# A change to a kernel

A Trainium2 kernel in raw Bass. Each change is traced through the code before it is run; then its result is given, and at the end why.

## The inputs

The reference program's inputs, by name, type and shape:

~~~text
x: float32 [1250, 512]
src: int32 [40000]
dst: int32 [40000]
edge_weight: float32 [40000]
L0_gnn_W_self: float32 [512, 512]
L0_gnn_W_neigh: float32 [512, 512]
L0_gnn_bias: float32 [512]
L0_gnn_gamma: float32 [512]
L0_gnn_beta: float32 [512]
L0_mix_Wq: float32 [512, 512]
L0_mix_bq: float32 [512]
L0_mix_Wk: float32 [512, 512]
L0_mix_bk: float32 [512]
L0_mix_Wv: float32 [512, 512]
L0_mix_bv: float32 [512]
L0_mix_Wo: float32 [512, 512]
L0_mix_bo: float32 [512]
L0_mix_W1: float32 [512, 256]
L0_mix_b1: float32 [256]
L0_mix_W2: float32 [256, 512]
L0_mix_b2: float32 [512]
L0_mix_g1: float32 [512]
L0_mix_be1: float32 [512]
L0_mix_g2: float32 [512]
L0_mix_be2: float32 [512]
L0_ffn_Wg: float32 [512, 16]
L0_ffn_bg: float32 [16]
L0_ffn_We: float32 [16, 512, 512]
L0_ffn_be: float32 [16, 512]
L1_gnn_W_conv: float32 [512, 128]
L1_gnn_b_conv: float32 [128]
L1_gnn_W_lin: float32 [128, 512]
L1_gnn_b_lin: float32 [512]
L1_mix_Wq: float32 [512, 512]
L1_mix_bq: float32 [512]
L1_mix_Wk: float32 [512, 512]
L1_mix_bk: float32 [512]
L1_mix_Wv: float32 [512, 512]
L1_mix_bv: float32 [512]
L1_mix_Wo: float32 [512, 512]
L1_mix_bo: float32 [512]
L1_mix_temperature: float32 [1]
L1_ffn_ln_g: float32 [512]
L1_ffn_ln_b: float32 [512]
L1_ffn_w_r: float32 [8, 512]
L1_ffn_b_r: float32 [8]
L1_ffn_W1: float32 [8, 512, 2048]
L1_ffn_b1: float32 [8, 2048]
L1_ffn_W2: float32 [8, 2048, 512]
L1_ffn_b2: float32 [8, 512]
~~~

## The kernel

This version passes the check below. Parts that the changes do not touch are left out, as marked.

~~~python
import math
from contextlib import ExitStack, contextmanager
import concourse.bass as bass
from concourse import mybir
ALU = mybir.AluOpType
ACT = mybir.ActivationFunctionType
F32 = mybir.dt.float32
F32R = mybir.dt.float32r
I32 = mybir.dt.int32
U32 = mybir.dt.uint32
BF16 = mybir.dt.bfloat16
AX_X = mybir.AxisListType.X
P = 128
D = 512
KD = D // P
NODES = 1250
NT = 125
T = NODES // NT
# ... lines 19 to 32 left out
PARTS = 3
ONE_HOT = T * BUCKET
CENTRE = ONE_HOT // 2
RING = 4
QUAD, DIGIT = 4, 6
# ... lines 38 to 41 left out
FULL = EDGES // P
REST = EDGES - FULL * P
DST = NB * BUCKET
BANKS = 4
# ... lines 46 to 60 left out
EXPERTS = 8
# ... lines 62 to 66 left out
class Steps:
    def __init__(self, engine, semaphore):
        self.engine, self.semaphore = engine, semaphore
        self.before, self.done, self.round, self.per_round = 0, 0, None, 0
    def count(self):
        if self.round is None:
            return self.before + self.done
        return self.round * self.per_round + (self.before + self.done)
    def step(self, instruction):
        instruction.then_inc(self.semaphore, 1)
        self.done += 1
    def settle(self):
        self.engine.wait_ge(self.semaphore, self.count())
    def link(self, instruction):
        self.step(instruction)
        self.settle()
    @contextmanager
    def rounds(self, n, per_round):
        self.before, self.done = self.before + self.done, 0
        with self.engine.Fori(0, n) as j:
            self.round, self.per_round = j, per_round
            yield j
            assert self.done == per_round, (self.done, per_round)
        self.before, self.done, self.round = self.before + n * per_round, 0, None
# ... lines 91 to 120 left out
def tile(a, t):
    return a[0:NT, t, :] if isinstance(t, int) else a[0:NT, bass.ds(t, 1), :].squeeze(1)
# ... lines 123 to 136 left out
    def sb(self, name, shape, dtype=F32):
        return self.stack.enter_context(self.nc.sbuf_tensor(self.prefix + name, shape, dtype))
# ... lines 139 to 153 left out
class Norm:
# ... lines 155 to 168 left out
    def variance(self, nc, steps, t=None):
        v = nc.vector
        mean, diff, var, std, rstd = (a[0:NT, :] if t is None else column(a, t)
                                      for a in (self.mean, self.diff, self.var, self.std, self.rstd))
        stats = self.stats[0:NT] if t is None else self.tile_stats(t)
        mean0, mean1, var0, var1 = ((stats[:, :, i] if t is None else stats[:, i:i + 1]) for i in (1, 4, 2, 5))
# ... lines 175 to 181 left out
        steps.engine.wait_ge(self.std_ready, 1 if t is None else t + 1)
# ... lines 183 to 187 left out
    def root(self, nc, act, t=None):
        act.wait_ge(self.var_ready, 1 if t is None else t + 1)
        std, var = (a[0:NT, :] if t is None else column(a, t) for a in (self.std, self.var))
        nc.scalar.activation(std, var, ACT.Sqrt).then_inc(self.std_ready, 1)
    def apply(self, nc, out, x, t):
        return nc.vector.tensor_scalar(out, x, column(self.mean, t), column(self.rstd, t),
                                       ALU.subtract, ALU.mult)
class Cut:
    def __init__(self, arena):
        self.arena, self.used = arena, 0
    def take(self, *shape):
        size = math.prod(shape)
        part = self.arena[:, self.used:self.used + size]
        self.used += size
        if len(shape) == 1:
            return part
        if len(shape) == 2:
            return part.rearrange("p (a b) -> p a b", a=shape[0])
        return part.rearrange("p (a b c) -> p a b c", a=shape[0], b=shape[1])
def twice(a):
    return a.unsqueeze(2).broadcast_to([a.shape[0], a.shape[1], 2])
class Positions:
    def __init__(self, nc, m, qkv, work, work2, turned, mixed_w, banks):
        cut = Cut(qkv[:].rearrange("p a t d -> p (a t d)"))
        self.hot = cut.take(NB * EP // 2).bitcast(BF16).rearrange("p (k n) -> p k n", k=BLOCKS)
        self.chosen = cut.take(BANKS, NB * BANK)
        self.same, self.from_own, self.from_bucket = (cut.take(CELL)[0:CELL] for _ in range(3))
        self.resume, self.upto, self.minus, self.prefix, self.over = (
            cut.take(QUARTERS, BLOCKS)[0:CELL] for _ in range(5))
        self.prefix_i = cut.take(QUARTERS, BLOCKS)[0:CELL].bitcast(I32)
        self.base_h = cut.take(QUARTERS * LOW)[0:CELL].bitcast(BF16).rearrange("p (q h k) -> p h q k", h=2, q=QUARTERS)
        self.base_rows = cut.take(QUARTERS * CELL // 2)[0:2 * LOW].bitcast(BF16)
        self.pick = cut.take(LOW // 2)[0:2 * LOW].bitcast(BF16)
        self.ident_h = cut.take(P // 2).bitcast(BF16)
        self.past = cut.take(QUARTERS, NG)[0:CELL]
        self.first_rows, self.first_row = cut.take(QUARTER)[0:CELL], cut.take(1)[0:CELL]
        self.part_h = cut.take(EP // 2).bitcast(BF16)
        self.groups, self.own_groups, self.groups_upto, self.last = (cut.take(QUARTERS)[0:CELL] for _ in range(4))
        self.groups_i = cut.take(QUARTERS)[0:CELL].bitcast(I32)
        self.table, self.end_row = cut.take(NG)[0:1], cut.take(QUARTERS, QUARTER)[0:1]
        self.quads = cut.take(NG // QUAD)[0:1]
        self.slots_i, self.words_i = cut.take(WORDS * WORD)[0:1].bitcast(I32), cut.take(WORDS)[0:1].bitcast(I32)
        self.numbers = cut.take(NG)[0:CELL]
        self.own_last = cut.take(QUARTERS, QUARTER)[0:CELL]
        assert cut.used <= 3 * T * D
        pieces = []
        for buffer in (work[:].rearrange("p u d -> p (u d)"), work2[:].rearrange("p u d -> p (u d)"),
                       turned[:].rearrange("p u k n -> p (u k n)")):
# ... lines 236 to 243 left out
        self.before, self.ones = m.sb("before_h", [P, P], BF16), m.sb("ones_h", [P, P], BF16)
# ... lines 245 to 255 left out
        names = ("padded dst_loaded loaded made filled zeroed hot_made counted cumulated negated totalled prefixed grouped offset "
                 "lasted past_made tabled base_made turned rowed picked placed taken slots_made chain")
        self.s = {n: m.sem("po_" + n) for n in names.split()}
    def load(self, sp, A, g):
        s = self.s
        for to, name, arrived in ((self.dst_i, "dst", s["dst_loaded"]), (self.src_i, "src", s["loaded"]),
                                  (self.weight, "edge_weight", s["loaded"])):
            sp.dma_start(to[:, 0:FULL], A[name][0:FULL * P].rearrange("(p e) -> p e", e=FULL)).then_inc(arrived, 16)
            if name == "dst":
                sp.wait_ge(s["padded"], 3)
            sp.dma_start(to[0:REST, FULL:FULL + 1], A[name][FULL * P:EDGES].rearrange("(p e) -> p e", e=1)).then_inc(arrived, 16)
# ... lines 267 to 309 left out
    def scatter(self, nc, pool, g):
        s = self.s
        pool.wait_ge(s["filled"], 16)
        for i, (n, first, last) in enumerate(UNITS):
            pool.wait_ge(s["slots_made"], i + 1)
            for e in range(n * SECTION + first * BANK, min(n * SECTION + last * BANK, FULL + 1)):
                rows = P if e < FULL else REST
                nc.gpsimd.indirect_dma_start(
                    g.sorted_edges, bass.IndirectOffsetOnAxis(ap=self.edge_slot[0:rows, e:e + 1], axis=0),
                    self.records[0:rows, e, :], None).then_inc(g.scattered, 16)
# ... lines 320 to 389 left out
        both = [CELL, QUARTERS, QUARTER]
# ... lines 391 to 432 left out
    def row_bases(self, nc, act):
        act.wait_ge(self.s["turned"], 1)
        nc.scalar.copy(self.base_rows, self.ps_base).then_inc(self.s["rowed"], 1)
    def count(self, pe, g):
# ... lines 437 to 460 left out
        last.then_inc(s["turned"], 1)
# ... lines 462 to 464 left out
        for i, (n, first, last) in enumerate(UNITS):
            if n > 1:
                pe.wait_ge(s["taken"], n)
            for j in range(first, last):
                bank = self.ps[0:P, n % 2, j, 0:NB * BANK]
                own = self.pick[:, n * BANKS + j:n * BANKS + j + 1]
                pe.matmul(bank, self.before[0:P, 0:P], self.hot[0:P, n * BANKS + j], start=True, stop=False)
                placed = pe.matmul(bank, own.broadcast_to([2 * LOW, P]), self.base_rows, start=False, stop=True)
# ... lines 473 to 480 left out
class Shared:
    def __init__(self, nc, stack):
        m = Memory(nc, stack)
        self.x, self.xn = None, m.sb("xn_rows", [P, T, D])
        self.ones, self.ident = m.sb("ones", [P, P]), m.sb("ident", [P, P])
        self.before, self.iota = m.sb("before", [P, P]), m.sb("iota", [P, ONE_HOT])
# ... lines 487 to 498 left out
        self.own = nc.dram_tensor("own", (NODES, D), F32).ap()
# ... lines 500 to 506 left out
def flow_attention(nc, A, g, arena):
    with ExitStack() as stack:
        m = Memory(nc, stack, "fa_")
        beta = m.sb("beta", [P, D])
        cut = Cut(arena)
        qkv = cut.take(3, T, D)
        q, k, v_ = (qkv[:, i] for i in range(3))
        work, work2, wo, w1, w2, mixed_w = (cut.take(*shape) for shape in (
            (2, D), (2, D), (KD, D), (KD, 2 * P), (2, D), (KD, D)))
        kv_t, k_sum, q_sum, b2 = cut.take(KD, P), cut.take(D), cut.take(D), cut.take(D)
# ... lines 517 to 527 stand in the diff
        sink, source = m.sb("sink", [P, T, HEADS]), m.sb("source", [P, T, HEADS])
        to_sink, to_source = m.sb("to_sink", [P, T, HEADS]), m.sb("to_source", [P, T, HEADS])
        share, e_sum = m.sb("share", [P, T, HEADS]), m.sb("e_sum", [P, HEADS])
        n1, n2, n3 = Norm(m, "n1"), Norm(m, "n2"), Norm(m, "n3")
        banks = m.psum("banks", [P, 8, D])
        ps_t = banks[:, 0:2, :]
        ps_a, ps_b, ps_c, ps_k, ps_q = (banks[:, i, :] for i in range(2, 7))
        ps_e = banks[:, 7, 0:HEADS]
        positions = Positions(nc, m, qkv, work, work2, turned, mixed_w, banks[:])
        lift = m.sb("lift", [P, T])
        names = ("weights lifted normed in_ready turned_out turned_ready q_done k_done v_done q_out k_out v_out q_ready k_ready "
# ... lines 539 to 541 left out
                 "tabled d_in d_turned d_ready d_done d_out f_in f_turned f_ready h_done h_ready f_done f_out chain")
# ... lines 543 to 545 left out
        late_turned, late_bank = k[:, 0:2, 0:KD * NT], banks[:, 7, 0:KD * NT]
        late_outputs = (ps_k, ps_q)
        def out(ps, t_rows=NT):
            return ps[0:NT, :]
        @block.sync
        def _(sp):
# ... lines 552 to 558 stand in the diff
            load_matrix(sp, w1, A["L0_mix_W1"], s["weights"])
            load_matrix(sp, w2, A["L0_mix_W2"], s["weights"])
            sp.dma_start(b1[:], A["L0_mix_b1"].rearrange("(k p) -> p k", p=P), allow_slow_non_contiguous=True).then_inc(s["weights"], 16)
            sp.wait_ge(s["weights"], 16 * 17)
            sp.wait_ge(g.x_loaded, 32)
            sp.wait_ge(s["v_done"], T + 2)
# ... lines 565 to 567 left out
            load_row(sp, rows["bq"], A["L0_gnn_bias"], s["late_weights"])
# ... lines 569 to 573 left out
            for t in range(T):
                for i, to in enumerate((g.neighbour, g.own)):
                    sp.wait_ge(s["side_copied"], 2 * t + i + 1)
                    for cut in ROW_CUTS:
                        sp.dma_start(to[tile_rows(cut, t)], side_out[cut, 2 * (t % 2) + i, :]).then_inc(s[f"side_stored{t % 2}"], 16)
# ... lines 579 to 589 left out
        def _(dve):
# ... lines 591 to 605 left out
            positions.ranks(nc, dve, c, [len(UNITS) - 1])
            for t in range(T):
                dve.wait_ge(s["normed"], t + 1)
                c.step(v.bn_stats(tile(n2.stats, t), tile(g.xn, t)))
            c.settle()
            n2.variance(nc, c)
# ... lines 612 to 620 stand in the diff
            def add_to_sums(t):
                for name, of, total in (("q", q, q_sum), ("k", k, k_sum)):
                    dve.wait_ge(s[name + "_ready"], t + 1)
                    if t > 1:
                        dve.wait_ge(s[name + "_summed"], t - 1)
                    v.tensor_tensor(total[r, :], tile(of, 0) if t == 1 else total[r, :], tile(of, t),
# ... lines 627 to 630 left out
            v.tensor_tensor(b2, b2, beta[:], ALU.add).then_inc(s["tabled"], 1)
            dve.wait_ge(s["tabled"], 1)
            for t in range(T):
# ... lines 634 to 641 left out
                add_bias("v", ps_c, v_, t)
            def softened(ps):
                c.step(v.tensor_scalar(ps[r, :], ps[r, :], FLOW_EPS, None, ALU.add))
            def dots(sink_to, source_to):
                with c.rounds(T // 2, 8) as j:
                    for u in range(2):
                        t = j * 2 + u
                        for buf, a, b_, to in ((work, q, ps_k, sink_to), (work2, k, ps_q, source_to)):
                            c.step(v.scalar_tensor_tensor(buf[r, u, :], tile(a, t), FLOW_EPS, b_[r, :], ALU.add, ALU.mult))
                    c.settle()
                    for u in range(2):
                        t = j * 2 + u
                        for buf, to in ((work, sink_to), (work2, source_to)):
                            c.step(v.reduce_sum(tile(to, t), heads(buf[r, u, :]), AX_X))
# ... lines 656 to 668 left out
            with c.rounds(T // 2, 0) as j:
                for u in range(2):
                    t = j * 2 + u
                    dve.wait_ge(s["scaled_used"], t + 1)
                    v.tensor_tensor(heads(work[r, u, :]), heads(tile(q, t)), over_head(tile(sink, t)),
# ... lines 674 to 685 left out
            with c.rounds(T // 2, 0) as j:
                for u in range(2):
                    t = j * 2 + u
                    dve.wait_ge(s["w_used"], t + 1)
                    v.tensor_tensor(heads(work[r, u, :]), heads(tile(v_, t)), over_head(tile(share, t)),
# ... lines 691 to 700 left out
            def scale_q(t, u):
                dve.wait_ge(s["d_turned"], t + 1)
                v.tensor_tensor(heads(work[r, u, :]), heads(tile(q, t)), over_head(tile(sink, t)),
                                ALU.mult).then_inc(s["d_in"], 1)
            def attended(t, u):
                dve.wait_ge(s["d_done"], t + 3)
                c.link(v.tensor_tensor(work2[r, u, :], out((ps_b, ps_c)[u]), rows["bo"][r, :], ALU.add))
                v.tensor_tensor(tile(v_, t), work2[r, u, :], tile(g.xn, t), ALU.add).then_inc(s["d_out"], 1)
                dve.wait_ge(s["d_out"], t + 2)
                c.step(v.bn_stats(n3.tile_stats(t), tile(v_, t)))
            scale_q(0, 0)
            scale_q(1, 1)
            for t in range(T):
                if t + 2 < T:
                    scale_q(t + 2, t % 2)
                attended(t, t % 2)
            c.settle()
# ... lines 718 to 738 stand in the diff
            positions.row_bases(nc, act)
            n1.root(nc, act)
            for t in range(T):
                act.wait_ge(s["lifted"], 1)
# ... lines 743 to 754 stand in the diff
                    nc.scalar.activation(tile(to, t), tile(to, t), ACT.Sigmoid).then_inc(s[name + "_ready"], 1)
            a = Steps(act, s["allocated"])
            staggered(a, 0, evacuate, sigmoids, nothing)
            def side(t):
                u = t % 2
                act.wait_ge(s["side_turned"], t + 1)
                act.wait_ge(s["v_done"], T + 2)
                nc.scalar.copy(turned[:, u].rearrange("p k n -> p (k n)"), ps_t[:, u, 0:KD * NT]).then_inc(s["side_ready"], 1)
                if t >= 2:
                    act.wait_ge(s[f"side_stored{u}"], 64 * (t // 2))
                for i, ps in enumerate((ps_a, ps_b)):
                    act.wait_ge(s["side_done"], 2 * t + i + 1)
                    nc.scalar.copy(side_out[0:NT, 2 * u + i, :], ps[0:NT, :]).then_inc(s["side_copied"], 1)
# ... lines 768 to 772 left out
            for i in range(KD):
                act.wait_ge(s["mix_done"], i + 1)
                nc.scalar.copy(mixed_w[:, i, :], (ps_b, ps_c)[i % 2]).then_inc(s["mix_out"], 1)
            def late_side(t, part):
                if part == "turn":
                    act.wait_ge(s["side_turned"], t + 1)
                    act.wait_ge(s["side_done"], 2 * t - 2)
                    nc.scalar.copy(late_turned[:, t % 2, :], late_bank).then_inc(s["side_ready"], 1)
# ... lines 781 to 784 left out
                nc.scalar.copy(side_out[0:NT, 2 * (t % 2) + part, :], late_outputs[part][0:NT, :]).then_inc(s["side_copied"], 1)
            def copy_d(t):
                copy_turned(s["d_turned"], s["d_ready"], s["d_done"], t, t % 2)
            copy_d(0)
            for t in range(T):
                if t + 1 < T:
                    copy_d(t + 1)
                for part in SIDE_IN_ATTEND.get(t, ()):
                    late_side(*part)
# ... lines 794 to 811 stand in the diff
        def _(pe):
            for n in ("turned_out", "v_done", "scaled_used", "w_used", "d_turned", "d_done", "f_turned", "h_done", "f_done"):
                pe.sem_inc(s[n], 2)
            pe.sem_inc(s["q_out"], 1)
            pe.sem_inc(s["k_out"], 1)
            pe.sem_inc(s["v_out"], 1)
# ... lines 818 to 821 left out
            pe.wait_ge(s["weights"], 16 * 17)
            b = Steps(pe, s["allocated"])
            ones = g.ones[0:NT, :]
            def turn(ready, done, source):
                def f(t, u):
                    pe.wait_ge(ready, t + 1)
                    for i in range(KD):
                        last = pe.transpose(ps_t[:, u, i * NT:(i + 1) * NT], source[0:NT, u, i * P:(i + 1) * P],
                                            g.ident[0:NT, 0:NT])
                    last.then_inc(done, 1)
                return f
            def linear(ps, u, weight):
                for i in range(KD):
                    last = pe.matmul(ps[0:NT, :], turned[:, u, i, :], weight[:, i, :], start=(i == 0), stop=(i == KD - 1))
                return last
            def project(t, u):
                pe.wait_ge(s["turned_ready"], t + 1)
# ... lines 839 to 843 left out
            turn_in = turn(s["in_ready"], s["turned_out"], work)
# ... lines 845 to 853 left out
            def side(t):
# ... lines 855 to 859 left out
                for i in range(KD):
                    last = pe.transpose(ps_t[:, u, i * NT:(i + 1) * NT], g.xn[0:NT, t, i * P:(i + 1) * P],
# ... lines 862 to 864 left out
                for n, (ps, weight) in enumerate(((ps_a, w["Wq"]), (ps_b, w["Wk"]))):
                    if t:
                        pe.wait_ge(s["side_copied"], 2 * t - 1 + n)
                    for i in range(KD):
                        last = pe.matmul(ps[0:NT, :], turned[:, u, i, :], weight[:, i, :], start=(i == 0),
                                         stop=(n == 0 and i == KD - 1))
                    if n == 1:
                        last = pe.matmul(ps[0:NT, :], g.ones[0:1, 0:NT], rows["bq"][0:1, :], start=False, stop=True)
# ... lines 873 to 875 left out
            def add_scaled(t, u):
                pe.wait_ge(s["scaled_ready"], t * 2 + 2)
                pe.matmul(ps_q, ones, work[0:NT, u, :], start=is_tile(t, 0), stop=is_tile(t, T - 1))
# ... lines 879 to 887 left out
            def products(t, u):
                pe.wait_ge(s["w_ready"], t + 1)
                pe.matmul(ps_e, ones, tile(share, t), start=is_tile(t, 0), stop=is_tile(t, T - 1))
                for i in range(KD):
                    last = pe.matmul(ps_a[:, i * P:(i + 1) * P], work[0:NT, u, i * P:(i + 1) * P],
# ... lines 893 to 911 left out
            def late_side(t, part):
                if part == "turn":
                    pe.wait_ge(s["side_ready"], t)
                    for i in range(KD):
                        last = pe.transpose(late_bank[:, i * NT:(i + 1) * NT], g.xn[0:NT, t, i * P:(i + 1) * P], g.ident[0:NT, 0:NT])
# ... lines 917 to 924 left out
                if part == 1:
                    last = pe.matmul(ps[0:NT, :], g.ones[0:1, 0:NT], rows["bq"][0:1, :], start=False, stop=True)
                last.then_inc(s["side_done"], 1)
            turn_d = turn(s["d_in"], s["d_turned"], work)
            turn_d(0, 0)
            for t in range(T):
                if t + 1 < T:
                    turn_d(t + 1, (t + 1) % 2)
                attend(t, t % 2)
                for part in SIDE_IN_ATTEND.get(t, ()):
                    late_side(*part)
            for part in SIDE_BEHIND_ATTEND:
                late_side(*part)
            pe.wait_ge(s["d_out"], T + 1)
            def ff_up(t, u):
                pe.wait_ge(s["f_ready"], t + 1)
                pe.wait_ge(s["h_ready"], t * 2 + 2)
                for half, ps in enumerate((ps_a, ps_b)):
                    for i in range(KD):
                        last = pe.matmul(ps[:, 0:NT], w1[:, i, half * P:(half + 1) * P], turned[:, u, i, :],
                                         start=(i == 0), stop=(i == KD - 1))
                last.then_inc(s["h_done"], 1)
            def ff_down(t, u):
                pe.wait_ge(s["h_ready"], t * 2 + 4)
                pe.wait_ge(s["f_out"], t + 1)
# ... lines 950 to 952 left out
            turn_f = turn(s["f_in"], s["f_turned"], work)
# ... lines 954 to 964 left out
def adjacency(nc, A, g, x, arena):
    BUFS, GATED = 3, 6
    with ExitStack() as stack:
        m = Memory(nc, stack, "ad_")
        edges = m.sb("edges", [P, SLOTS_PER_P, FIELDS])
        to = m.sb("to", [P, BUFS, QUAD, ONE_HOT], BF16)
# ... lines 971 to 973 left out
        weights = totals[:, 0]
        loaded, numbered, marked, made, used, freed, allowed, moved, looped, arrived = (m.sem(n) for n in (
            "loaded", "numbered", "marked", "made", "used", "freed", "allowed", "moved", "looped", "arrived"))
# ... lines 977 to 989 left out
        def _(sp):
# ... lines 991 to 1000 left out
            for cut in ROW_CUTS:
                sp.dma_start(g.xn[cut], g.neighbour.rearrange("(t p) d -> p t d", p=NT)[cut]).then_inc(arrived, 16)
# ... lines 1003 to 1009 left out
        def _(pool):
            nc.gpsimd.memset(row[:, :, 0, :, MARKED:], 1.0).then_inc(numbered, 1)
            for b in range(T):
                pool.wait_ge(moved, ((b + 1) * NT - 1) // BUCKET + 1)
                own = weights[0:NT, b, b * NT:(b + 1) * NT]
                nc.gpsimd.tensor_tensor(own, own, g.ident[0:NT, 0:NT], ALU.add).then_inc(looped, 1)
            pool.wait_ge(looped, T)
        @block.vector
        def _(dve):
# ... lines 1019 to 1021 left out
            for j in range(NG // QUAD):
# ... lines 1023 to 1025 left out
                if j >= BUFS:
                    dve.wait_ge(used, (j - BUFS + 1) * QUAD + 1)
                rows = [row[:, u, n].rearrange("p t (n c) -> p t n c", c=2) for n in range(1 + PARTS)]
                v.tensor_tensor(rows[0][:, :, 0:MARKED // 2], pairs(g.rows_h[:, 0:MARKED], MARKED), field(j, 0, MARKED), ALU.is_equal).then_inc(marked, 1)
                v.tensor_tensor(to[:, u].rearrange("p t (n c) -> p t n c", c=2), pairs(g.columns_h, ONE_HOT), field(j, 1, ONE_HOT),
                                ALU.is_equal).then_inc(marked, 1)
                dve.wait_ge(marked, 2 * j + 1)
                for n in range(PARTS):
                    last = v.tensor_tensor(rows[1 + n], rows[0], field(j, 2 + n, P), ALU.mult)
                last.then_inc(made, 1)
        @block.scalar
        def _(act):
            zero = g.iota[:, 0:ONE_HOT].unsqueeze(1).broadcast_to([P, 2, ONE_HOT])
            def clear(slot):
                nc.scalar.activation(ps[:, slot, :, 0:ONE_HOT], zero, ACT.Copy, scale=0.0).then_inc(freed, 1)
            for b in range(RING):
                clear((b + 1) % RING)
            for b in range(NB):
                if b + 1 < NB:
                    end = act.value_load(g.bucket_end[0:1, b:b + 1], min_val=1, max_val=NG + 1)
                    act.wait_ge(used, end)
                else:
                    act.wait_ge(used, NG + 1)
                act.wait_ge(freed, b + 1)
                nc.scalar.copy(totals[:, :, :, b * BUCKET:(b + 1) * BUCKET],
# ... lines 1051 to 1056 left out
        def _(pe):
            pe.sem_inc(used, 1)
            def product(j, u, slot):
# ... lines 1060 to 1064 left out
                pe.matmul(ps_c, row[:, at, 0, u, :], to[:, at, u, :], start=False, stop=False, skip_group_check=True)
                if u == 0:
                    pe.wait_ge(made, j + 1)
                for n in range(PARTS):
                    last = pe.matmul(ps_w, row[:, at, 1 + n, u, :], to[:, at, u, :], start=False, stop=False, skip_group_check=True)
                last.then_inc(used, 1)
            def load_word(i):
                return pe.value_load(g.slot_words[0:1, i:i + 1], min_val=0, max_val=(1 << QUAD * DIGIT) - 1)
            ahead = load_word(0)
            for j in range(NG // QUAD):
                if j % WORD == 0:
                    word = ahead
                for u in range(QUAD):
                    if j % WORD == 1 and u == 1 and j // WORD + 1 < WORDS:
                        ahead = load_word(j // WORD + 1)
                    product(j, u, pe.snap((word >> (u * DIGIT + j % WORD * SLOT)) & (RING - 1)))
FT = DFF // P
FC = DFF // D
HALF = KD * DFF
class Experts:
    def __init__(self, nc, A, stack, arena):
        m = Memory(nc, stack, "ex_")
        self.up, self.down = A["L1_ffn_W1"], A["L1_ffn_W2"]
        self.weights = arena
        self.b1, self.turned = m.sb("b1", [P, EXPERTS * FT]), m.sb("turned", [P, KD, P])
# ... lines 1090 to 1094 left out
    def load(self, sp, e, u):
        up, down = (w[e] if isinstance(e, int) else w[bass.ds(e, 1)].squeeze(0) for w in (self.up, self.down))
        at = 2 * u * HALF
        sp.dma_start(self.weights[:, at:at + HALF].rearrange("p (k f) -> p k f", k=KD),
                     up.rearrange("(k p) f -> p k f", p=P)).then_inc(self.loaded[u, "up"], 16)
        sp.dma_start(self.weights[:, at + HALF:at + 2 * HALF].rearrange("p (f d) -> p f d", f=FT),
# ... lines 1101 to 1110 left out
class Scalars:
    def __init__(self, m, name):
        self.stats, self.both = m.sb(name + "_stats", [P, 2, 6]), m.sb(name + "_both", [P, T, 2])
# ... lines 1114 to 1134 left out
    def take(self, v, c, x, t):
        self.moments(v, c, x, t)
        self.one_root(v, c, t)
# ... lines 1138 to 1151 left out
def scatter_rows(nc, g, choices):
    for i in choices:
        n, t = divmod(i, T)
        nc.gpsimd.indirect_dma_start(
            g.slot_rows, bass.IndirectOffsetOnAxis(ap=g.slots[0:NT, n, t:t + 1], axis=0),
            g.xn[0:NT, t, :], None).then_inc(g.rows_scattered, 16)
def turned_in(nc, out, turned, x):
    for k in range(KD):
        last = nc.scalar.activation(out[:, k, :], turned[:, k, :], ACT.Identity, bias=x.ln_b[:, k:k + 1], scale=x.ln_g[:, k:k + 1])
    return last
def nodes(nc, A, g, x, arena, weights, counts, h):
    with ExitStack() as stack:
# ... lines 1164 to 1176 left out
        bq, bk, bv, b_lin, bo = (at(early + (18 + i) * D, D) for i in range(5))
# ... lines 1178 to 1188 left out
        normed, turned = m.sb("normed", [P, 2, D]), m.sb("turned", [P, 2, KD * NT])
        qw, kw, both = m.sb("qw", [P, 2, D]), m.sb("kw", [P, 2, D]), m.sb("both", [P, D])
        scaled, turned_row, b1_rows, conv_spread = kw, qw, both[:, 0:P], both[:, P:2 * P]
        be = x.turned[:].rearrange("p k n -> p (k n)")
# ... lines 1193 to 1202 left out
        qk, q_sum, k_sum, sink, alloc, comp, scale, tmp = small
# ... lines 1204 to 1212 left out
        whole, shift = m.sb("whole", [P, T]), m.sb("shift", [P, T])
        banks = m.psum("banks", [P, 8, D])
        names = ("own_first own_in lin_in qkv_in rest_in tail_in rows_out parts_in of_tile_made degrees product_done taken "
                 "ec_ready column_summed ec_normed turned_out moved_out gate_done logits scored shifted_ready chosen fetched odds_ready gate_ready "
                 "spread_ready row_done row_ready y_done y_taken ln_ready pooled q_done k_done v_done conv_done q_out k_out v_out conv_out "
# ... lines 1218 to 1228 left out
        def _(sp):
# ... lines 1230 to 1233 left out
            own = g.own.rearrange("(t p) d -> p t d", p=NT)
            for name, tiles in (("own_first", slice(0, FIRST_T)), ("own_in", slice(FIRST_T, T))):
                for cut in ROW_CUTS:
                    sp.dma_start(g.x[cut, tiles], own[cut, tiles]).then_inc(s[name], 16)
# ... lines 1238 to 1243 left out
            for buffer, name in ((b_lin, "gnn_b_lin"), (bo, "mix_bo")):
# ... lines 1245 to 1249 left out
            for buffer, name in ((bq, "mix_bq"), (bk, "mix_bk"), (bv, "mix_bv")):
# ... lines 1251 to 1257 left out
            for buffer, name in ((x.ln_g, "ln_g"), (x.ln_b, "ln_b")):
                sp.dma_start(buffer[:], A["L1_ffn_" + name].rearrange("(k p) -> p k", p=P),
                             allow_slow_non_contiguous=True).then_inc(s["rest_in"], 16)
# ... lines 1261 to 1277 left out
        def _(act):
            def evacuate(key, to, bank):
                n = TURN[key]
                act.wait_ge(s["turned_out"], n + 1)
                nc.scalar.copy(to, bank).then_inc(s["moved_out"], 1)
            evacuate(("gate_w", 0), gate_t, turn_bank(("gate_w", 0))[:, 0:KD * EXPERTS_0].rearrange("p (k e) -> p k e", k=KD))
            def ec_normal(t):
                act.wait_ge(s["ec_ready"], t + 1)
                if t >= 2:
                    act.wait_ge(s["turned_out"], TURN["gate", t - 2] + 1)
                nc.scalar.activation(normed[r, t % 2, :], tile(g.x, t), ACT.Identity, bias=column(n1.lift, t),
                                     scale=n1.rstd(t)).then_inc(s["ec_normed"], 1)
            def gate_sums(t):
                act.wait_ge(s["turned_out"], TURN["gate", t] + 1)
# ... lines 1292 to 1305 left out
            for i, span in enumerate(spans):
                nc.scalar.copy(agg_t[:, span], banks[:, 1 + i, 0:span.stop - span.start]).then_inc(s["dinv_moved"], 1)
# ... lines 1308 to 1311 left out
            for t in range(T):
                if t >= 2:
                    act.wait_ge(s["conv_done"], t - 1)
                evacuate(("ln", t), turned[:, t % 2, :], turn_bank(("ln", t))[:, 0:KD * NT])
# ... lines 1316 to 1319 left out
            def value_out(t):
                if t >= 2:
                    act.wait_ge(s["out_done"], t - 1)
                evacuate(("value", t), turned[:, t % 2, :], turn_bank(("value", t))[:, 0:KD * NT])
            def row_out(t):
                if t >= 2:
                    act.wait_ge(s["logits_done"], t - 1)
                act.wait_ge(s["turned_out"], TURN["row", t] + 1)
                turned_in(nc, turned_row[:, t % 2, 0:KD * NT].rearrange("p (k n) -> p k n", k=KD),
                          turn_bank(("row", t))[:, 0:KD * NT].rearrange("p (k n) -> p k n", k=KD), x).then_inc(s["moved_out"], 1)
            def lift(t):
                act.wait_ge(s["h_ready"], t + 1)
                nc.scalar.activation(tile(g.xn, t), tile(g.x, t), ACT.Identity, bias=column(shift, t),
                                     scale=n1.second(t)).then_inc(s["rows_made"], 1)
                nc.scalar.activation(tile(g.x, t), tile(g.x, t), ACT.Identity, bias=column(n1.lift, t),
                                     scale=column(whole, t)).then_inc(s["lifted"], 1)
# ... lines 1336 to 1346 left out
            turned_in(nc, x.turned, banks[:, 3, :].rearrange("p (k n) -> p k n", k=KD), x)
        @block.vector
        def _(dve):
# ... lines 1350 to 1365 left out
            def combine(t):
# ... lines 1367 to 1370 left out
                n1.take(v, c, tile(g.x, t), t)
                c.link(v.scalar_tensor_tensor(tile(g.x, t), tile(g.x, t), n1.mean(t), gamma[r], ALU.subtract, ALU.mult))
                c.link(v.scalar_tensor_tensor(tile(g.x, t), tile(g.x, t), n1.rstd(t), tile(h, t), ALU.mult, ALU.add))
                n1.take(v, c, tile(g.x, t), t)
# ... lines 1375 to 1395 left out
            c.link(v.tensor_tensor(b_lin, b_lin, bo, ALU.add))
# ... lines 1397 to 1405 left out
            def after_expert(t):
# ... lines 1407 to 1410 left out
                n1.take(v, c, tile(g.x, t), t)
                if t >= 2:
                    dve.wait_ge(s["turned_out"], TURN["ln", t - 2] + 1)
# ... lines 1414 to 1416 left out
            def add_biases(t):
                for name, bank, bias, to in (("q", 1, bq, qw[r, t % 2, :]), ("k", 2, bk, kw[r, t % 2, :]),
                                             ("v", 3, bv, tile(g.xn, t))):
                    dve.wait_ge(s[name + "_done"], t + 1)
                    v.tensor_tensor(to, banks[r, bank, :], bias[r], ALU.add).then_inc(s[name + "_out"], 1)
# ... lines 1422 to 1449 left out
            for ours, theirs, to in ((q_sum, k_sum, alloc), (k_sum, q_sum, comp)):
                c.link(v.scalar_tensor_tensor(tmp[r], theirs[r], eps, qk[r], ALU.mult, ALU.add))
                c.link(v.tensor_tensor(tmp[r], tmp[r], sink[r], ALU.mult))
                c.link(v.scalar_tensor_tensor(to[r], ours[r], eps, tmp[r], ALU.mult, ALU.add))
                c.link(v.tensor_scalar(to[r], to[r], DH * eps * eps + eps, None, ALU.add))
# ... lines 1455 to 1460 left out
            c.link(v.scalar_tensor_tensor(scale[r], comp[r], float(D), qk[r], ALU.mult, ALU.mult))
            c.link(v.tensor_tensor(scale[r], scale[r], sink[r], ALU.mult))
            c.link(v.tensor_tensor(scale[r], scale[r], alloc[r], ALU.mult))
            def value(t):
                if t >= 2:
                    dve.wait_ge(s["turned_out"], TURN["value", t - 2] + 1)
                v.tensor_tensor(heads(scaled[r, t % 2, :]), heads(tile(g.xn, t)), over_head(tile(scale, t)),
                                ALU.mult).then_inc(s["value_ready"], 1)
            def out(t):
# ... lines 1470 to 1476 left out
                c.link(v.tensor_scalar(column(shift, t), n1.mean(t), -1.0, n1.second(t), ALU.mult, ALU.mult))
# ... lines 1478 to 1546 left out
            own = [gate_of[n][r, :] for n in range(2)]
            c.link(v.tensor_scalar(own[0], odds[r, :], 1.0, None, ALU.add))
            c.link(v.reciprocal(own[0], own[0]))
            c.link(v.tensor_tensor(own[1], odds[r, :], own[0], ALU.mult))
            for n in range(2):
                c.step(v.tensor_tensor(chosen_slot[0][r, :], first_low[r, :], own[n], ALU.mult))
                c.link(v.scalar_tensor_tensor(chosen_slot[1][r, :], first_low[r, :], -1.0, own[1 - n], ALU.add, ALU.mult))
                c.link(v.tensor_tensor(g.gates[r, n, :], chosen_slot[0][r, :], chosen_slot[1][r, :], ALU.subtract))
        @block.tensor
        def _(pe):
# ... lines 1557 to 1563 left out
            def turn_tile(key, rows):
                bank = ring(key)
                for k in range(KD):
                    last = pe.transpose(bank[:, k * NT:(k + 1) * NT], rows[:, k * P:(k + 1) * P], g.ident[r, r])
                last.then_inc(s["turned_out"], 1)
# ... lines 1569 to 1574 left out
            def product(t):
                if t >= 3:
                    pe.wait_ge(s["taken"], t - 2)
                for b in range(T):
                    last = pe.matmul(banks[r, t % 3, :], counts[r, b, t * NT:(t + 1) * NT], g.xn[r, b, :],
# ... lines 1580 to 1591 left out
            for t in range(T):
# ... lines 1593 to 1595 left out
                if t == 2:
# ... lines 1597 to 1600 left out
                    last.then_inc(s["turned_out"], 1)
# ... lines 1602 to 1615 left out
            pe.transpose(ring(("b1", 0))[:, 0:P], b1_rows, g.ident[:]).then_inc(s["turned_out"], 1)
# ... lines 1617 to 1633 left out
            def project(t):
                arrived(("ln", t))
                for name, bank, matrix in (("q", 1, wq), ("k", 2, wk), ("v", 3, wv), ("conv", 6, w_conv)):
# ... lines 1637 to 1644 left out
                    for k in range(KD):
                        last = pe.matmul(banks[r, bank, 0:GCN] if name == "conv" else banks[r, bank, :],
                                         turned[:, t % 2, k * NT:(k + 1) * NT], matrix[:, k, :], start=(k == 0), stop=(k == KD - 1))
# ... lines 1648 to 1711 left out
def expert_tiles(nc, A, g, x):
    with ExitStack() as stack:
        m = Memory(nc, stack, "et_")
        turned, hidden_t = x.turned, m.sb("hidden_t", [P, FT, P])
        rows_in, y = m.sb("rows_in", [P, D]), m.sb("y", [P, D])
        b2, marks = m.sb("b2", [P, EXPERTS, D]), m.sb("marks", [P, T, P])
        turned_marks = hidden_t[:].rearrange("p f n -> p (f n)")[:, 0:T * NT]
        ps_t, ps_y = m.psum("ps_t", [P, D]), m.psum("ps_y", [P, D])
# ... lines 1720 to 1759 left out
        def _(pool):
# ... lines 1761 to 1778 left out
            for t in range(T):
# ... lines 1780 to 1783 left out
                nc.gpsimd.tensor_tensor(g.x[0:NT, t, :], g.x[0:NT, t, :], g.xn[0:NT, t, :], ALU.add).then_inc(s["low_added"], 1)
# ... lines 1785 to 1792 left out
            for t in range(T):
                pool.wait_ge(s["high_scaled"], t + 1)
                nc.gpsimd.tensor_tensor(g.x[0:NT, t, :], g.x[0:NT, t, :], g.xn[0:NT, t, :], ALU.add).then_inc(s["high_added"], 1)
            pool.wait_ge(s["high_added"], T)
        @block.vector
        def _(dve):
            def move_turned(t):
                dve.wait_ge(s["rows_turned"], t + 1)
                for k in range(KD):
                    last = nc.vector.tensor_scalar(turned[:, k, :], ps_t[:, k * P:(k + 1) * P], x.ln_g[:, k:k + 1], x.ln_b[:, k:k + 1],
                                                   ALU.mult, ALU.add)
                last.then_inc(s["rows_ready"], 1)
# ... lines 1805 to 1809 left out
            with used_tiles(dve) as t:
# ... lines 1811 to 1814 left out
                nc.vector.tensor_tensor(y[:], ps_y[:], b2[:, bass.ds(e, 1), :].squeeze(1), ALU.add).then_inc(s["y_out"], 1)
# ... lines 1816 to 1821 left out
        def _(act):
# ... lines 1823 to 1838 left out
            for t in range(T):
                act.wait_ge(g.gathered[t], 16)
                nc.scalar.activation(g.xn[0:NT, t, :], g.xn[0:NT, t, :], ACT.Copy,
                                     scale=g.gates[0:NT, 1, t:t + 1]).then_inc(s["high_scaled"], 1)
            act.wait_ge(s["tiles_done"], last_end(act) + 1)
            for n, first in enumerate(range(0, T, KD)):
                act.wait_ge(s["marks_turned"], n + 1)
                size = min(KD, T - first) * NT
                nc.scalar.copy(turned_marks[:, first * NT:first * NT + size], mark_bank(n)[:, 0:size]).then_inc(s["marks_ready"], 1)
# ... lines 1848 to 1902 left out
def program(nc, A):
    with ExitStack() as stack:
        g = Shared(nc, stack)
        arena = Memory(nc, stack).sb("arena", [P, 2 * 2 * HALF])
        weights, counts = (arena[:, i * T * DST:(i + 1) * T * DST].rearrange("p (t n) -> p t n", t=T) for i in range(2))
        rows = arena[:, 2 * T * DST:2 * T * DST + T * D].rearrange("p (t d) -> p t d", t=T)
# ... lines 1909 to 1926 left out
    arrays, A = {}, {}
# ... lines 1928 to 1933 left out
        A[name] = nc.dram_tensor(name, a.shape, _mybir.dt.from_np(a.dtype), kind="ExternalInput").ap()
# ... lines 1935 to 1938 left out
~~~

## The check

Each version is built for the chip and then run in the instruction-level simulator with its race detector on. The run must end, and the outputs must be finite and agree with the reference within bounds. A version can fail by a data race, a semaphore race, a deadlock, NaN or inf, wrong values, a read of memory that it has not written, or a refusal by the build. The simulator fills memory that was never written with NaN and refuses most reads of bytes that still belong to an earlier tile.

## Change 1, to the kernel above

~~~diff
--- before.py
+++ after.py
@@ -517,11 +517,11 @@
         assert cut.used <= 2 * T * DST
         w = {n: m.sb(n, [P, KD, D]) for n in ("Wq", "Wk", "Wv")}
         w["Wo"] = wo
-        rows = {n: m.sb(n, [P, D]) for n in ("bq", "bk", "bv", "be1")}
+        rows = {n: m.sb(n, [P, D]) for n in ("bq", "bk", "bv")}
         rows["b2"] = b2
         after = Cut(arena[:, 2 * T * DST + T * D:])
-        for n in ("bo", "g1", "g2", "be2"):
-            rows[n] = after.take(D)
+        rows["bo"] = after.take(D)
+        scale_1, shift_1, scale_2, shift_2 = (m.sb(n, [P, KD]) for n in ("g1", "be1", "g2", "be2"))
         b1 = m.sb("b1", [P, 2])
         turned = m.sb("turned", [P, 2, KD, NT])
         hidden = m.sb("hidden", [P, 2, 2, NT])
@@ -552,7 +552,9 @@
             positions.load(sp, A, g)
             for n in ("Wq", "Wk", "Wv"):
                 load_matrix(sp, w[n], A["L0_mix_" + n], s["weights"])
-            for n in ("g1", "be1", "bq", "bk", "bv", "g2", "be2", "bo", "b2"):
+            for n, to in (("g1", scale_1), ("be1", shift_1), ("g2", scale_2), ("be2", shift_2)):
+                sp.dma_start(to[:], A["L0_mix_" + n].rearrange("(k p) -> p k", p=P), allow_slow_non_contiguous=True).then_inc(s["weights"], 16)
+            for n in ("bq", "bk", "bv", "bo", "b2"):
                 load_row(sp, rows[n], A["L0_mix_" + n], s["weights"])
             load_row(sp, beta, A["L0_gnn_beta"], s["weights"])
             load_matrix(sp, w["Wo"], A["L0_mix_Wo"], s["weights"])
@@ -612,9 +614,7 @@
             dve.wait_ge(s["weights"], 16 * 17)
             def prepare(t, u):
                 dve.wait_ge(s["turned_out"], t + 1)
-                c.link(n2.apply(nc, work[r, u, :], tile(g.xn, t), t))
-                c.link(v.tensor_tensor(work[r, u, :], work[r, u, :], rows["g1"][r, :], ALU.mult))
-                v.tensor_tensor(work[r, u, :], work[r, u, :], rows["be1"][r, :], ALU.add).then_inc(s["in_ready"], 1)
+                n2.apply(nc, work[r, u, :], tile(g.xn, t), t).then_inc(s["in_ready"], 1)
             def add_bias(name, ps, to, t):
                 dve.wait_ge(s[name + "_done"], t + (3 if name == "v" else 1))
                 v.tensor_tensor(tile(to, t), out(ps), rows["b" + name][r, :], ALU.add).then_inc(s[name + "_out"], 1)
@@ -718,21 +718,32 @@
             n3.variance(nc, c)
             def prepare_ff(t, u):
                 dve.wait_ge(s["f_turned"], t + 1)
-                c.link(n3.apply(nc, work[r, u, :], tile(v_, t), t))
-                c.link(v.tensor_tensor(work[r, u, :], work[r, u, :], rows["g2"][r, :], ALU.mult))
-                v.tensor_tensor(work[r, u, :], work[r, u, :], rows["be2"][r, :], ALU.add).then_inc(s["f_in"], 1)
+                n3.apply(nc, work[r, u, :], tile(v_, t), t).then_inc(s["f_in"], 1)
+            def move_turned(t, u):
+                dve.wait_ge(s["f_turned"], t + 3)
+                dve.wait_ge(s["h_done"], t + 1)
+                for k in range(KD):
+                    last = v.tensor_scalar(turned[:, u, k, :], ps_t[:, u, k * NT:(k + 1) * NT], scale_2[:, k:k + 1], shift_2[:, k:k + 1],
+                                           ALU.mult, ALU.add)
+                last.then_inc(s["f_ready"], 1)
             def add_up(t, u):
                 c.link(v.tensor_tensor(work2[r, u, :], tile(v_, t), rows["b2"][r, :], ALU.add))
                 dve.wait_ge(s["f_done"], t + 3)
                 v.tensor_tensor(work2[r, u, :], work2[r, u, :], ps_c[r, :], ALU.add).then_inc(s["f_out"], 1)
                 dve.wait_ge(s["f_out"], t + 2)
                 c.step(v.tensor_tensor(tile(g.x, t), tile(g.x, t), work2[r, u, :], ALU.add))
-            for t in range(3):
+            for t in range(2):
                 prepare_ff(t, t % 2)
-            for t in range(T):
+            move_turned(0, 0)
+            prepare_ff(2, 0)
+            for t in range(T):
+                if t + 1 < T:
+                    move_turned(t + 1, (t + 1) % 2)
                 if t + 3 < T:
                     prepare_ff(t + 3, (t + 1) % 2)
-                add_up(t, t % 2)
+                if t:
+                    add_up(t - 1, (t - 1) % 2)
+            add_up(T - 1, (T - 1) % 2)
             c.settle()
         @block.scalar
         def _(act):
@@ -743,12 +754,19 @@
                 nc.scalar.activation(tile(g.xn, t), tile(g.x, t), ACT.Identity, bias=column(lift, t),
                                      scale=column(n1.rstd, t)).then_inc(s["normed"], 1)
             n2.root(nc, act)
-            def copy_turned(done, ready, used, t, u):
+            act.wait_ge(s["weights"], 16 * 17)
+            def copy_turned(done, ready, used, t, u, scale=None, shift=None):
                 act.wait_ge(done, t + 3)
                 act.wait_ge(used, t + 1)
-                nc.scalar.copy(turned[:, u].rearrange("p k n -> p (k n)"), ps_t[:, u, 0:KD * NT]).then_inc(ready, 1)
+                if scale is None:
+                    nc.scalar.copy(turned[:, u].rearrange("p k n -> p (k n)"), ps_t[:, u, 0:KD * NT]).then_inc(ready, 1)
+                    return
+                for k in range(KD):
+                    last = nc.scalar.activation(turned[:, u, k, :], ps_t[:, u, k * NT:(k + 1) * NT], ACT.Identity,
+                                                bias=shift[:, k:k + 1], scale=scale[:, k:k + 1])
+                last.then_inc(ready, 1)
             def evacuate(t, u):
-                copy_turned(s["turned_out"], s["turned_ready"], s["v_done"], t, u)
+                copy_turned(s["turned_out"], s["turned_ready"], s["v_done"], t, u, scale_1, shift_1)
             def sigmoids(t, u):
                 for name, to in (("q", q), ("k", k)):
                     act.wait_ge(s[name + "_out"], t + 2)
@@ -794,18 +812,13 @@
             n3.root(nc, act)
             for part in SIDE_BEHIND_ATTEND:
                 late_side(*part)
-            def evacuate_ff(t, u):
-                copy_turned(s["f_turned"], s["f_ready"], s["h_done"], t, u)
             def gelu(t, u):
                 act.wait_ge(s["h_done"], t + 3)
                 act.wait_ge(s["f_done"], t + 1)
                 nc.scalar.activation(hidden[:, u, 0, :], ps_a[:, 0:NT], ACT.Gelu, bias=b1[:, 0:1]).then_inc(s["h_ready"], 1)
                 nc.scalar.activation(hidden[:, u, 1, :], ps_b[:, 0:NT], ACT.Gelu, bias=b1[:, 1:2]).then_inc(s["h_ready"], 1)
-            evacuate_ff(0, 0)
             for t in range(T):
                 gelu(t, t % 2)
-                if t + 1 < T:
-                    evacuate_ff(t + 1, (t + 1) % 2)
                 for part in SIDE_IN_FF.get(t, ()):
                     late_side(*part)
         @block.tensor
~~~

### Trace

1. Hunks in order.
 - Setup: `be1` leaves the [P, D] rows. `g1`, `g2`, `be2` leave `after`, where `bo` remains. Four [P, KD] tensors appear: `scale_1, shift_1, scale_2, shift_2`.
 - SP: four rearranged loads and five row loads, all on `weights`.
 - DVE `prepare`: one instruction instead of three, incrementing `in_ready`.
 - DVE feed-forward: `prepare_ff` shrinks, `move_turned` (PSUM banks 0/1 to `turned`, increments `f_ready`) is new, and the loop is reordered.
 - ACT: a wait on `weights`; `copy_turned` can scale and shift; `evacuate` passes `scale_1, shift_1`.
 - ACT feed-forward: `evacuate_ff` and its calls go.

2. Does `weights` still reach 16 * 17? The loads are three matrices Wq, Wk, Wv, four new columns, five rows, beta, Wo, w1, w2 and b1: 3 + 4 + 5 + 1 + 1 + 2 + 1 = 17. Before, it was 3 + 9 + 1 + 1 + 2 + 1 = 17. The waited value is the total of all of them, so it means that every load has landed.

3. Who writes the new names before they are read? `sp.dma_start(to[:], ... "(k p) -> p k")` fills all 128 partitions and all four columns. DVE reads `scale_2` after `dve.wait_ge(s["weights"], 16 * 17)`. ACT reads `scale_1` after its own added wait of the same value. Could that ACT wait block the loads? The printed SP lines before the b1 load contain no wait on ACT except what `positions.load` contains; its printed wait is `padded`, whose incrementer is not printed, and ACT has already passed `row_bases` and `n2.root`. DVE waits for the same loads at about this place, so no new cycle appears.

4. Are the values the same? Formerly `work = norm * g + b` along features, then a transpose. Now the transpose puts feature `i * P + p` on partition p of block i, and `scale[:, k:k + 1]` holds element `k * P + p`. Activation computes func(scale * in + bias) with Identity, so the affine result is the same. `tensor_scalar` with MULT then ADD gives the same thing for the second norm.

5. Are the operands legal? The PSUM source is [128, NT] FP32, one tensor input, with two [P, 1] scalars of one dtype. The Trainium skill's Vector pages demand exactly that shared dtype, and allow only one PSUM tensor input. All operands start at partition 0. Output goes to SBUF `turned[:, u, k, :]`. Both forms also occur elsewhere, in `turned_in` and in the experts' `move_turned`.

6. Do the removed `c.link` calls in `prepare` break a count? `rounds` asserts `self.done == per_round`, so a static count would fail if `prepare` ran inside it. `add_to_sums` tests `t == 1` and `t > 1` in Python, and `add_bias("v", ps_c, v_, t)` sits in `for t in range(T)`, an unrolled loop. The call of `prepare` itself is in left-out lines, but beside these it belongs to that unrolled code. ACT's `staggered(a, 0, ...)` contains no `a.step` in `evacuate`, before or after.

7. Does `prepare` lose an ordering? The old first instruction was already `n2.apply`, with nothing settled inside `prepare` before it, so its inputs `mean` and `rstd` were already safe. The in-place chain on `work` has gone, so no link is needed. `work[u]` is overwritten only after `turned_out >= t + 1`, which with the initial 2 means tile t - 2 was transposed.

8. Feed-forward on DVE, first trips. `f_turned` and `h_done` start at 2. `prepare_ff(0)` and `(1)` pass at 1 and 2. `move_turned(0)` needs `f_turned >= 3`, PE's turn 0, which needs `f_in >= 1`: given. `h_done >= 1` holds. `prepare_ff(2)` needs 3: met. Trip t = 0: `move_turned(1)` needs `f_turned` 4 and `h_done` 2; `prepare_ff(3)` needs 4; no add. Trip t = 1: `move_turned(2)` needs turn 2 and `h_done` 3, that is `ff_up(0)`, which has `f_ready` 1. Then `prepare_ff(4)` and `add_up(0)`.

9. Middle trip t = 5: `move_turned(6)` needs turn 6 and `ff_up(4)`; `prepare_ff(8, 0)` needs `f_turned` 9, also turn 6; `add_up(4)` needs `f_done >= 7`, `ff_down(4)`, whose wait `f_out >= 5` is met by the initial 1 and adds 0 to 3. Last trip t = 9: neither move nor prepare, `add_up(8)`, then `add_up(9)` with `f_done >= 12`. Each tile is prepared, moved and added once.

10. Can delaying `add_up` by a tile deadlock PE? `move_turned(t + 1)` precedes `add_up(t - 1)`, and `ff_down(t)` needs that add. So turn t + 1 has to be issued before `ff_down(t)`. The PE loop is in left-out lines 954 to 964. The neighbouring attention loop issues `turn_d(t + 1)` before `attend(t)`; such an order works here: turn t + 1 follows `ff_down(t - 1)`, which needs `add_up(t - 2)`, made in trip t - 1. The opposite order would lock, and the printed lines do not exclude it; nothing printed shows it either.

11. Is `ps_t[:, u]` overwritten while DVE reads it? Turn t + 2 needs `f_in >= t + 3`, from `prepare_ff(t + 2)`. For t = 0, `move_turned(0, 0)` is issued before `prepare_ff(2, 0)`; later, `move_turned(t + 1)` precedes `prepare_ff(t + 3)`. DVE is strict FIFO, so the increment follows the read. The other bank may be written meanwhile, which is no collision.

12. Is `turned[:, u]` safe with its new writer? `h_done >= t + 1` means `ff_up(t - 2)` has read it. For tiles 0 and 1 the last reader is the attention, and DVE passed `d_done` up to T + 2 in `attended(9)`. ACT's earlier writes were read by those same matmuls, so they are ordered through PE. Only the fourth instruction increments `f_ready`; the queue's in-order completion covers the first three. The four ACT activations rely likewise on strict FIFO.

13. Does ACT lose a needed wait with `evacuate_ff`? `gelu` has its own `h_done` and `f_done` waits, and `hidden` depends on nothing from the evacuation. `f_ready` has a single incrementer, DVE, and the late side work merely moves earlier.

14. `after` still hands `bo` its old address. Space shrinks by 2048 bytes against 64 added per partition. No printed line still reads the removed rows.

15. Weighing: no printed line yields a fault. The riskiest new access is DVE's read of `ps_t` against PE's next transpose, closed by `move_turned` standing before the `prepare_ff` that raises `f_in`. The remaining doubt is the unseen PE order in step 10. The forecast is a pass.

Verdict before the run: it passes the check (chance of passing: 86 in 100).

### Result

The version passed the check. It also gave the right result on a Trainium2 chip.

## Why change 1 passed

A near version failed with a data race:

~~~text
PsumBankConflict: PSUM bank conflict (core 0): DVE READ(fa_banks) and the earlier Activation READ(fa_banks) both use PSUM bank 0, partitions 0-31, and nothing orders them: the earlier instruction is Activation instruction #119 and engine DVE is only synchronized with Activation instructions through #115.
Prior Instruction I-2358 : ACT Activation wait:S[fa_h_done]>=1 out=[dt.float32@fa_turned_set:[[1000, 128], [1, 125]]] in=[dt.float32@fa_banks_set:[[4096, 128], [1, 125]], dt.float32@fa_be2_set:[[4, 128], [1, 1]], dt.float32@fa_g2_set:[[4, 128], [1, 1]], 0] func=ActivationFunctionType.Identity 
[cut]
~~~

From that version to this one (the hunks that bear on the fault; 3 others are left out):

~~~diff
--- before.py
+++ after.py
@@ -720,8 +720,8 @@
                 dve.wait_ge(s["f_turned"], t + 1)
                 n3.apply(nc, work[r, u, :], tile(v_, t), t).then_inc(s["f_in"], 1)
-            def move_half(t, u):
+            def move_turned(t, u):
                 dve.wait_ge(s["f_turned"], t + 3)
                 dve.wait_ge(s["h_done"], t + 1)
-                for k in range(len(HALF_K), KD):
+                for k in range(KD):
                     last = v.tensor_scalar(turned[:, u, k, :], ps_t[:, u, k * NT:(k + 1) * NT], scale_2[:, k:k + 1], shift_2[:, k:k + 1],
                                            ALU.mult, ALU.add)
@@ -735,12 +735,14 @@
             for t in range(2):
                 prepare_ff(t, t % 2)
-            move_half(0, 0)
+            move_turned(0, 0)
             prepare_ff(2, 0)
             for t in range(T):
                 if t + 1 < T:
-                    move_half(t + 1, (t + 1) % 2)
+                    move_turned(t + 1, (t + 1) % 2)
                 if t + 3 < T:
                     prepare_ff(t + 3, (t + 1) % 2)
-                add_up(t, t % 2)
+                if t:
+                    add_up(t - 1, (t - 1) % 2)
+            add_up(T - 1, (T - 1) % 2)
             c.settle()
         @block.scalar
@@ -754,5 +756,5 @@
             n2.root(nc, act)
             act.wait_ge(s["weights"], 16 * 17)
-            def copy_turned(done, ready, used, t, u, scale=None, shift=None, own=None):
+            def copy_turned(done, ready, used, t, u, scale=None, shift=None):
                 act.wait_ge(done, t + 3)
                 act.wait_ge(used, t + 1)
@@ -760,5 +762,5 @@
                     nc.scalar.copy(turned[:, u].rearrange("p k n -> p (k n)"), ps_t[:, u, 0:KD * NT]).then_inc(ready, 1)
                     return
-                for k in range(KD) if own is None else own:
+                for k in range(KD):
                     last = nc.scalar.activation(turned[:, u, k, :], ps_t[:, u, k * NT:(k + 1) * NT], ACT.Identity,
                                                 bias=shift[:, k:k + 1], scale=scale[:, k:k + 1])
@@ -811,6 +813,4 @@
             for part in SIDE_BEHIND_ATTEND:
                 late_side(*part)
-            def evacuate_ff(t, u):
-                copy_turned(s["f_turned"], s["f_ready"], s["h_done"], t, u, scale_2, shift_2, HALF_K)
             def gelu(t, u):
                 act.wait_ge(s["h_done"], t + 3)
~~~

The riskiest place is `ps_t[:, u]`: PE transposes into it and `move_turned` now reads it on DVE. In this version one engine alone evacuates those banks in the feed-forward part. `move_turned` waits for `f_turned` at `t + 3` and `h_done` at `t + 1`, and stands before the `prepare_ff` whose `f_in` lets PE transpose into that bank again. With `evacuate_ff` gone, ACT does not read `ps_t` there at all.

The near version split each tile: ACT took the blocks of `HALF_K` through `evacuate_ff`, DVE took `range(len(HALF_K), KD)` through `move_half`. Both waited on the same PE and `h_done` counts and neither waited on the other, so both read one bank. The message names that pair: a DVE read and Activation I-2358, an Identity with `fa_g2` and `fa_be2`, on bank 0, partitions 0-31, with DVE synchronized only through Activation #115. The halves use different columns, but the PSUM page counts a collision by bank and quadrant, reads against reads included. `for k in range(KD)` in `move_turned` and the removal of `evacuate_ff` put the whole tile on one engine. The new order of `add_up` is not what the message concerns.

The trace in hindsight. The forecast held. Steps 11 and 13 come nearest to deciding it: step 11 orders DVE's reads of `ps_t` against PE, and step 13 notes that ACT's evacuation has gone. Neither states that two readers of one bank collide, the hazard of the near version, so the reasons are only part of the case. Step 14's "Space shrinks by 2048 bytes against 64 added" holds for the data sizes: four [P, KD] FP32 tensors hold 4 * 4 * 4 = 64 bytes, and the dropped `be1` row frees 512 * 4 = 2048, which is right for `m.sb`. Step 5 credits the Vector pages with the limit of one PSUM tensor input, which the PSUM page states. Step 10 rested on left-out lines 954 to 964, step 6 on the unseen call of `prepare`, step 3 on who raises `padded`; the pass settles that none of these locks or fails the build.

To carry over. When the evacuation of a PSUM tile moves to another engine or is split between two, check that no two engines touch one bank and quadrant unordered, reads against reads and disjoint columns included.
